# Sharing the gate product and its low-part split between the Pool and Vector engines in the second phase

A Trainium2 kernel in raw Bass, reviewed for correctness before it was run.

## The reference

~~~python
import numpy as np
import jax
import jax.numpy as jnp
def _softmax(x, axis=-1):
    return jax.nn.softmax(x, axis=axis)
def _gelu(x):
    return jax.nn.gelu(x, approximate=True)
def _silu(x):
    return jax.nn.silu(x)
def _sigmoid(x):
    return jax.nn.sigmoid(x)
def _layernorm(x, axis=-1, eps=1e-05):
    m = jnp.mean(x, axis=axis, keepdims=True)
    v = jnp.var(x, axis=axis, keepdims=True)
    return (x - m) / jnp.sqrt(v + eps)
def _scatter_add(tgt, idx, src, axis=0):
    return tgt.at[idx].add(src)
def _segment_sum(src, seg, n):
    return jax.ops.segment_sum(src, seg, n)
kernel_name = 'mk_decoder_preln_d1_seqx_r8_b1c0e4'
def setup_inputs(seed: int=0):
    np.random.seed(seed)
    _w = jnp.asarray
    def _rec_inputs():
        import jax
        import jax.numpy as jnp
        _rk = jax.random.key(seed)
        x = 7.22e-05 + 1 * jax.random.normal(jax.random.fold_in(_rk, 1), (16, 128, 256), jnp.float32)
        _lenS = 128 - jax.random.randint(jax.random.fold_in(_rk, 7), (16,), 0, max(1, 128 // 4) + 1, jnp.int32)
        _lenS2 = 128 - jax.random.randint(jax.random.fold_in(_rk, 8), (16,), 0, max(1, 128 // 4) + 1, jnp.int32)
        _ctx_2048P = jax.random.normal(jax.random.fold_in(_rk, 11), (16, 16, 256), jnp.float32)
        _ctx_2048c = jax.random.dirichlet(jax.random.fold_in(_rk, 511), 0.3 * jnp.ones((16,), jnp.float32), (16, 128))
        _ctx_2048t = jnp.einsum('bsk,bkd->bsd', _ctx_2048c, _ctx_2048P)
        _ctx_2048t = _ctx_2048t * jax.lax.rsqrt(jnp.mean(jnp.square(_ctx_2048t)) + 1e-12) * 0.953939
        ctx_2048 = 4.13588e-05 + 0.999923 * (_ctx_2048t + 0.3 * jax.random.normal(jax.random.fold_in(_rk, 611), (16, 128, 256), jnp.float32))
        return (x, ctx_2048)
    x, ctx_2048 = _rec_inputs()
    def _L0_attn_setup():
        import jax, jax.numpy as jnp
        import numpy as np
        D_MODEL = 256
        N_HEADS = 16
        D_HEAD = D_MODEL // N_HEADS
        WINDOW = 64
        SCALE = D_HEAD ** (-0.5)
        key = jax.random.key(seed)
        ks = jax.random.split(key, 5)
        B, S = (2, 512)
        x = jax.random.normal(ks[0], (B, S, D_MODEL), dtype=jnp.float32)
        W_qkv = jax.random.normal(ks[1], (D_MODEL, 3 * D_MODEL), dtype=jnp.float32) * D_MODEL ** (-0.5)
        b_qkv = jax.random.normal(ks[2], (3 * D_MODEL,), dtype=jnp.float32) * 0.02
        W_out = jax.random.normal(ks[3], (D_MODEL, D_MODEL), dtype=jnp.float32) * D_MODEL ** (-0.5)
        b_out = jax.random.normal(ks[4], (D_MODEL,), dtype=jnp.float32) * 0.02
        return {'x': x, 'W_qkv': W_qkv, 'b_qkv': b_qkv, 'W_out': W_out, 'b_out': b_out}
    _L0_attn_all = _L0_attn_setup()
    _L0_attn_in = {k: v for k, v in _L0_attn_all.items() if k in ('W_qkv', 'b_qkv', 'W_out', 'b_out')}
    del _L0_attn_all
    def _L0_xattn_setup():
        import jax, jax.numpy as jnp
        import numpy as np
        B, S, DIM, HD = (4, 128, 256, 128)
        H = DIM // HD
        GN_EPS = 0.001
        def _decay_masks(n_heads, seq_len):
            gam = 1.0 - 2.0 ** (-5.0 - jnp.arange(n_heads, dtype=jnp.float32))
            idx = jnp.arange(seq_len, dtype=jnp.float32)
            expo = idx[None, :] - idx[:, None]
            D = jnp.where(expo[None, :, :] <= 0, gam[:, None, None] ** expo[None, :, :], 0.0)
            return D / jnp.sqrt(D.sum(axis=-1))[:, None, :]
        key = jax.random.key(seed)
        ks = jax.random.split(key, 8)
        x = jax.random.normal(ks[0], (B, S, DIM), dtype=jnp.float32)
        k = jax.random.normal(ks[1], (B, S, DIM), dtype=jnp.float32)
        v = jax.random.normal(ks[2], (B, S, DIM), dtype=jnp.float32)
        Wh = jax.random.normal(ks[3], (H, HD, HD), dtype=jnp.float32) / np.sqrt(HD)
        wg_w = jax.random.normal(ks[4], (DIM, DIM), dtype=jnp.float32) / np.sqrt(DIM)
        wo_w = jax.random.normal(ks[5], (DIM, DIM), dtype=jnp.float32) / np.sqrt(DIM)
        gn_gamma = jnp.ones((DIM,), dtype=jnp.float32)
        gn_beta = jnp.zeros((DIM,), dtype=jnp.float32)
        return {'x': x, 'k': k, 'v': v, 'Wh': Wh, 'wg_w': wg_w, 'wo_w': wo_w, 'gn_gamma': gn_gamma, 'gn_beta': gn_beta}
    _L0_xattn_all = _L0_xattn_setup()
    _L0_xattn_in = {k: v for k, v in _L0_xattn_all.items() if k in ('Wh', 'wg_w', 'wo_w', 'gn_gamma', 'gn_beta')}
    del _L0_xattn_all
    def _L0_ffn_setup():
        import jax, jax.numpy as jnp
        import numpy as np
        DIM = 256
        N_EXPERTS = 8
        TOP_K = 2
        key = jax.random.key(seed)
        ks = jax.random.split(key, 5)
        x = jax.random.normal(ks[0], (4, 512, DIM), dtype=jnp.float32)
        W_up = jax.random.normal(ks[1], (DIM, DIM), dtype=jnp.float32) * (1.0 / np.sqrt(DIM))
        W_down = jax.random.normal(ks[2], (DIM, DIM), dtype=jnp.float32) * (1.0 / np.sqrt(DIM))
        W_gate = jax.random.normal(ks[3], (N_EXPERTS, DIM), dtype=jnp.float32) * (1.0 / np.sqrt(DIM))
        W_expert = jax.random.normal(ks[4], (DIM, DIM), dtype=jnp.float32) * (1.0 / np.sqrt(DIM))
        return {'x': x, 'W_up': W_up, 'W_down': W_down, 'W_gate': W_gate, 'W_expert': W_expert}
    _L0_ffn_all = _L0_ffn_setup()
    _L0_ffn_in = {k: v for k, v in _L0_ffn_all.items() if k in ('W_up', 'W_down', 'W_gate', 'W_expert')}
    del _L0_ffn_all
    return {'x': x, 'ctx_2048': ctx_2048, 'L0_attn_W_qkv': _L0_attn_in['W_qkv'], 'L0_attn_b_qkv': _L0_attn_in['b_qkv'], 'L0_attn_W_out': _L0_attn_in['W_out'], 'L0_attn_b_out': _L0_attn_in['b_out'], 'L0_xattn_Wh': _L0_xattn_in['Wh'], 'L0_xattn_wg_w': _L0_xattn_in['wg_w'], 'L0_xattn_wo_w': _L0_xattn_in['wo_w'], 'L0_xattn_gn_gamma': _L0_xattn_in['gn_gamma'], 'L0_xattn_gn_beta': _L0_xattn_in['gn_beta'], 'L0_ffn_W_up': _L0_ffn_in['W_up'], 'L0_ffn_W_down': _L0_ffn_in['W_down'], 'L0_ffn_W_gate': _L0_ffn_in['W_gate'], 'L0_ffn_W_expert': _L0_ffn_in['W_expert']}
def reference(x, ctx_2048, L0_attn_W_qkv, L0_attn_b_qkv, L0_attn_W_out, L0_attn_b_out, L0_xattn_Wh, L0_xattn_wg_w, L0_xattn_wo_w, L0_xattn_gn_gamma, L0_xattn_gn_beta, L0_ffn_W_up, L0_ffn_W_down, L0_ffn_W_gate, L0_ffn_W_expert):
    import jax
    import jax.numpy as jnp
    def _L0_attn_ref(x, W_qkv, b_qkv, W_out, b_out):
        import jax, jax.numpy as jnp
        import numpy as np
        D_MODEL = 256
        N_HEADS = 16
        D_HEAD = D_MODEL // N_HEADS
        WINDOW = 64
        SCALE = D_HEAD ** (-0.5)
        B, S, D = x.shape
        nb = S // WINDOW
        qkv = x @ W_qkv + b_qkv
        q, k, v = jnp.split(qkv, 3, axis=-1)
        def to_blocks(t):
            return t.reshape(B, nb, WINDOW, N_HEADS, D_HEAD).transpose(0, 3, 1, 2, 4)
        q, k, v = (to_blocks(q), to_blocks(k), to_blocks(v))
        scores = jnp.einsum('bhnqd,bhnkd->bhnqk', q, k) * SCALE
        causal = jnp.tril(jnp.ones((WINDOW, WINDOW), dtype=bool))
        scores = jnp.where(causal, scores, -jnp.inf)
        attn = jax.nn.softmax(scores, axis=-1)
        out = jnp.einsum('bhnqk,bhnkd->bhnqd', attn, v)
        out = out.transpose(0, 2, 3, 1, 4).reshape(B, S, D)
        return out @ W_out + b_out
    def _L0_xattn_ref(x, k, v, Wh, wg_w, wo_w, gn_gamma, gn_beta):
        import jax, jax.numpy as jnp
        import numpy as np
        B, S, DIM, HD = (4, 128, 256, 128)
        H = DIM // HD
        GN_EPS = 0.001
        def _decay_masks(n_heads, seq_len):
            gam = 1.0 - 2.0 ** (-5.0 - jnp.arange(n_heads, dtype=jnp.float32))
            idx = jnp.arange(seq_len, dtype=jnp.float32)
            expo = idx[None, :] - idx[:, None]
            D = jnp.where(expo[None, :, :] <= 0, gam[:, None, None] ** expo[None, :, :], 0.0)
            return D / jnp.sqrt(D.sum(axis=-1))[:, None, :]
        b, s, dim = x.shape
        h, hd, _ = Wh.shape
        xh = x.reshape(b, s, h, hd)
        kh = k.reshape(b, s, h, hd)
        vh = v.reshape(b, s, h, hd)
        Q = jnp.einsum('bshd,hde->bshe', xh, Wh)
        K = jnp.einsum('bshd,hde->bshe', kh, Wh)
        V = jnp.einsum('bshd,hde->bshe', vh, Wh)
        scores = jnp.einsum('bshe,bthe->bhst', Q, K) / jnp.sqrt(jnp.float32(hd))
        Dn = _decay_masks(h, s)
        masked = scores * Dn[None, :, :, :]
        A = jnp.maximum(jnp.abs(masked.sum(axis=0)), 1.0)
        O = jnp.einsum('hst,bthe->bshe', A, V).reshape(b, s, dim)
        mu = O.mean(axis=-1, keepdims=True)
        var = O.var(axis=-1, keepdims=True)
        Y = (O - mu) / jnp.sqrt(var + GN_EPS) * gn_gamma + gn_beta
        W = jax.nn.relu(x @ wg_w)
        return W * Y @ wo_w
    def _L0_ffn_ref(x, W_up, W_down, W_gate, W_expert):
        import jax, jax.numpy as jnp
        import numpy as np
        DIM = 256
        N_EXPERTS = 8
        TOP_K = 2
        logits = jnp.einsum('bsd,ed->bse', x, W_gate)
        routing_weights, selected_experts = jax.lax.top_k(logits, TOP_K)
        shared_out = jnp.einsum('bsd,od->bso', jax.nn.relu(jnp.einsum('bsd,od->bso', x, W_up)), W_down)
        rw = jax.nn.softmax(routing_weights, axis=-1)
        expert_out = jnp.einsum('bsd,do->bso', x, W_expert)
        moe_out = jnp.sum(rw, axis=-1, keepdims=True) * expert_out
        return shared_out + moe_out
    x = x + _L0_attn_ref(_layernorm(x, axis=-1), L0_attn_W_qkv, L0_attn_b_qkv, L0_attn_W_out, L0_attn_b_out)
    x = x + _L0_xattn_ref(_layernorm(x, axis=-1), ctx_2048, ctx_2048, L0_xattn_Wh, L0_xattn_wg_w, L0_xattn_wo_w, L0_xattn_gn_gamma, L0_xattn_gn_beta)
    x = x + _L0_ffn_ref(_layernorm(x, axis=-1), L0_ffn_W_up, L0_ffn_W_down, L0_ffn_W_gate, L0_ffn_W_expert)
    return x
_drawn_inputs = setup_inputs
def setup_inputs(seed=0):
    import zlib
    import numpy as np
    out = dict(_drawn_inputs(seed))
    spreads = {'L0_xattn_gn_gamma': (1.0, 0.2), 'L0_xattn_gn_beta': (0.0, 0.1)}
    factors = {'L0_attn_b_out': 3.044, 'L0_ffn_W_gate': 8.0}
    for name, (base, spread) in spreads.items():
        noise = np.random.default_rng([zlib.crc32(name.encode()), seed]).standard_normal(out[name].shape)
        drawn = base * np.exp(spread * noise) if base else spread * noise
        out[name] = jnp.asarray(drawn.astype(out[name].dtype))
    for name, factor in factors.items():
        out[name] = (out[name] * factor).astype(out[name].dtype)
    return out
~~~

## The kernel before

This version passed the check below.

Parts that the change does not touch are left out, as marked.

~~~python
from contextlib import ExitStack
import concourse.bass as bass
from concourse import mybir
ALU = mybir.AluOpType
ACT = mybir.ActivationFunctionType
F32 = mybir.dt.float32
F32R = mybir.dt.float32r
BF16 = mybir.dt.bfloat16
AX_X = mybir.AxisListType.X
P = 128
LN_EPS = 1e-5
GN_EPS = 1e-3
WINDOW = 64
HEADS = 16
DH = 16
ATT_SCALE = float(DH) ** -0.5
def kernel_body(nc, x, ctx_in, first_in, w_qkv, const_in, weights_in, mask_in, out):
    B, S, D = x.shape
    KT = D // P
    TPC = 2
    NC = B // TPC
    TOK = TPC * P
    NW = S // WINDOW
    HPH = HEADS // KT
    PAIRS = HEADS // 2
    VW = DH + 1
    W2 = KT * D
    E = weights_in.shape[1] // KT - 6 * D
    W_EX = KT * (D + E)
    STEPS = NC - 2
    PART = (3 * W2 + W_EX) // STEPS
    assert S == P and D == 2 * P and NW == 2 and PART * STEPS == 3 * W2 + W_EX
    with ExitStack() as ctx:
        def sb(name, shape, dt=F32):
            return ctx.enter_context(nc.sbuf_tensor(name, shape, dt))
        def pb(name):
            return ctx.enter_context(nc.psum_tensor(name, [P, 512], F32))
        def sem(name):
            return ctx.enter_context(nc.semaphore(name))
# ... lines 40 to 42 left out
        v_all = sb("v_all", [P, NC, KT, TOK])
        wT_all = sb("wT_all", [P, KT, NC, TOK])
        first_sb = sb("first_sb", [P, P + 2 * KT + HPH])
        wqkv_raw = sb("wqkv_raw", [P, KT, 3 * D])
# ... lines 47 to 85 left out
        on = sb("on", [P, TPC, D])
        yT = sb("yT", [P, KT, TOK])
        z_full = sb("z_full", [P, KT, TOK])
        zT = pair("zT", [P, KT, TOK])
        x2n = sb("x2n", [P, TPC, D])
        x2nT = pair("x2nT", [P, KT, TOK])
# ... lines 92 to 104 left out
        mask_sel = mask_sb[:, 0:P]
        mask = mask_sb[:, P:P + WINDOW]
        def part_of(packed, first, width):
            return tuple(p.rearrange("p a b -> p (a b)")[:, first:first + KT * width]
                         .rearrange("p (k n) -> p k n", k=KT) for p in (packed[0][:, :, :], packed[1][:, :, :]))
        wout = tuple(p[:, 0] for p in wag)
        wg = tuple(p[:, 1] for p in wag)
        wo = part_of(later, 0, D)
        wup = part_of(later, W2, D)
        wdn = part_of(later, 2 * W2, D)
        wex = part_of(later, 3 * W2, D + E)
        s_bank = [pb("s_bank0"), pb("s_bank1")]
        t_bank = [pb("t_bank0"), pb("t_bank1")]
        o_bank = pb("o_bank")
        g_bank = [pb("g_bank0"), pb("g_bank1")]
        c_bank = pb("c_bank")
        ld_x0, ld_x1, ld_x, ld_ctx, ld_ctx_all, ld_first, ld_wqkv, ld_mask, ld_const, ld_wag, ld_w = map(
            sem, "ld_x0 ld_x1 ld_x ld_ctx ld_ctx_all ld_first ld_wqkv ld_mask ld_const ld_wag ld_w".split())
        zeros_set, small_set, pool_const, first_keys = map(sem, "zeros_set small_set pool_const first_keys".split())
        wqkv_hi, wqkv_lo, wag_hi, wag_lo, later_hi, later_lo = map(
            sem, "wqkv_hi wqkv_lo wag_hi wag_lo later_hi later_lo".split())
        gram_ps, gram_sb_done, gram_hi, gram_lo = map(sem, "gram_ps gram_sb_done gram_hi gram_lo".split())
        hT_ps, k_ps, q_ps, v_ps, attT_ps, y_ps = map(sem, "hT_ps k_ps q_ps v_ps attT_ps y_ps".split())
        x1nT_ps, w_ps, qp_ps, vx_ps, sc_ps = map(sem, "x1nT_ps w_ps qp_ps vx_ps sc_ps".split())
        s_ps, pT_ps, pv_ps = map(sem, "s_ps pT_ps pv_ps".split())
        k_sb, q_sb, v_sb, x1_sb, w_sb, qp_sb, vx_sb = map(sem, "k_sb q_sb v_sb x1_sb w_sb qp_sb vx_sb".split())
        hT_hi, hT_lo, attT_hi, attT_lo, x1nT_hi, x1nT_lo = map(
            sem, "hT_hi hT_lo attT_hi attT_lo x1nT_hi x1nT_lo".split())
        max_sb, sub_sb, exp_sb, pT_sb, rsum_sb, att_sb = map(sem, "max_sb sub_sb exp_sb pT_sb rsum_sb att_sb".split())
        kh_dma = sem("kh_dma")
        ag1, pe1, ps1, hn_sb, xb_sb = map(sem, "ag1 pe1 ps1 hn_sb xb_sb".split())
        ag2, pe2, ps2, x1n_sb = map(sem, "ag2 pe2 ps2 x1n_sb".split())
        ag3, nm3, pe3, ps3, sh3, on_sb, on1_sb = map(sem, "ag3 nm3 pe3 ps3 sh3 on_sb on1_sb".split())
        ag4, nm4, pe4, ps4, sh4, x2n_sb = map(sem, "ag4 nm4 pe4 ps4 sh4 x2n_sb".split())
        dec_sb, abs_sb, aT_sb = map(sem, "dec_sb abs_sb aT_sb".split())
        o_ps, yT_ps, z_ps, x2nT_ps, up_ps, ex_ps, dn_ps = map(sem, "o_ps yT_ps z_ps x2nT_ps up_ps ex_ps dn_ps".split())
        yT_sb, z_sb, zT_hi, zT_lo, x2_sb = map(sem, "yT_sb z_sb zT_hi zT_lo x2_sb".split())
        x2nT_hi, x2nT_lo, uT_hi, uT_lo = map(sem, "x2nT_hi x2nT_lo uT_hi uT_lo".split())
        top_sb, ld_sb, es_sb, ed_sb, ei_sb, rw_sb, moe_sb, acc_sb, out_sb = map(
            sem, "top_sb ld_sb es_sb ed_sb ei_sb rw_sb moe_sb acc_sb out_sb".split())
        st_out = sem("st_out")
        out_dram = out.rearrange("(c t) s d -> s c t d", t=TPC)
        x_dram = x.rearrange("(c t) s d -> s c t d", t=TPC)
        def tiles(ap):
            return ap.rearrange("p (t d) -> p t d", t=TPC)
        def halves(bank, n=512):
            return bank[:, 0:n].rearrange("p (k n) -> p k n", k=KT)
        def z_of(c):
            if type(c) is int and c == 1:
                return moe[:, :, :], uT
            return z_full[:, :, :], zT
        UNITS = TPC * KT
        NK = HPH
        VX_BANKS = [g_bank[0], t_bank[1], g_bank[0], t_bank[1], g_bank[0], g_bank[0], s_bank[1], g_bank[1]]
        WAKE = 26
        DVE_BLOCKS, ACT_BLOCKS, POOL_BLOCKS = range(0, 5), range(5, 7), range(7, 8)
        EX_BANKS = (s_bank[1], g_bank[0])
        block = ctx.enter_context(nc.Block())
        @block.sync
        def _(sp):
            sp.dma_start(tiles(x_all[:, 0, :]), x_dram[:, 0]).then_inc(ld_x0, 16)
            sp.dma_start(wqkv_raw[:, :, :], w_qkv.rearrange("(k p) n -> p k n", p=P)).then_inc(ld_wqkv, 16)
            sp.dma_start(tiles(x_all[:, 1, :]), x_dram[:, 1]).then_inc(ld_x1, 16)
            sp.dma_start(mask_sb[:, :], mask_in).then_inc(ld_mask, 16)
            sp.dma_start(w_raw[:, 0:2 * W2], weights_in[:, 0:2 * W2]).then_inc(ld_wag, 16)
            sp.dma_start(x_all[:, 2:NC, :].rearrange("p c (t d) -> p c t d", t=TPC), x_dram[:, 2:NC]).then_inc(ld_x, 16)
            sp.dma_start(ctxT[:, :, :], ctx_in[0]).then_inc(ld_ctx, 16)
            def spread_keys(c):
                sp.wait_ge(k_sb, c + 1)
                sp.wait_ge(s_ps, UNITS * c)
                for h in range(HPH):
                    rows = slice(DH * h, DH * h + DH)
                    sp.dma_start(k_heads[rows, :, h, :], kT[rows, :, :]).then_inc(kh_dma, 16)
            sp.wait_ge(first_keys, HPH)
            spread_keys(1)
            sp.dma_start(w_raw[:, 2 * W2:], weights_in[:, 2 * W2:]).then_inc(ld_w, 16)
            sp.dma_start(v_all[:, :, :, :], ctx_in.rearrange("c p k n -> p c k n")).then_inc(ld_ctx_all, 16)
            with sp.Fori(1, NC - 1) as c:
                spread_keys(c + 1)
                sp.wait_ge(sc_ps, c)
                sp.dma_start(ctxT[:, :, :], ctx_in[c]).then_inc(ld_ctx, 16)
            with sp.Fori(0, NC) as c:
                sp.wait_ge(out_sb, c + 1)
                sp.dma_start(out_dram[:, c], tiles(x_all[:, c, :])).then_inc(st_out, 16)
            sp.wait_ge(st_out, 16 * NC)
        @block.gpsimd
        def _(pool):
            pool.memset(zeros[:, :], 0.0).then_inc(zeros_set, 1)
# ... lines 193 to 209 left out
            def split_later(s):
# ... lines 211 to 214 left out
                pool.tensor_tensor(later[1][:, s, :], raw, later[0][:, s, :].bitcast(F32),
                                   ALU.subtract).then_inc(later_lo, 1)
            norm1(0)
            pool.memset(v_pairs[:, :, :, :, :, :], 0.0).then_inc(pool_const, 1)
# ... lines 219 to 225 left out
            for h in POOL_BLOCKS:
                pool.tensor_tensor(k_heads[:, :, h, :], kT[:, :, :],
                                   head_rows[:, h:h + 1].unsqueeze(2).broadcast_to([P, KT, TOK]),
                                   ALU.mult).then_inc(first_keys, 1)
            norm1(1)
            pool.wait_ge(ld_wag, 16)
            def split_wag(m):
                raw = w_raw[:, m * W2:(m + 1) * W2].rearrange("p (k n) -> p k n", k=KT)
                pool.tensor_copy(wag[0][:, m], raw).then_inc(wag_hi, 1)
                pool.wait_ge(wag_hi, m + 1)
                pool.tensor_tensor(wag[1][:, m], raw, wag[0][:, m].bitcast(F32), ALU.subtract).then_inc(wag_lo, 1)
            split_wag(0)
            split_wag(1)
# ... lines 239 to 241 left out
            def attention(i, first, more):
                if more:
                    norm1(i + 2)
                if first:
# ... lines 246 to 248 left out
                    pool.tensor_tensor(gram[1][:, :, :], gram_sb[:, :, :], gram[0][:, :, :].bitcast(F32),
                                       ALU.subtract).then_inc(gram_lo, 1)
                if more:
                    split_later(i)
# ... lines 253 to 256 left out
                attention(i, False, True)
            attention(NC - 2, False, False)
            attention(NC - 1, False, False)
            def scale_and_shift(c, tensors, ag, nm, pe, ps, sh, eps):
                _, mv, ve, rs, neg_mean, shift = tensors
                pool.wait_ge(ag, TPC * (c + 1))
                if type(c) is not int or c > 0:
                    pool.wait_ge(sh, c)
                pool.tensor_tensor(neg_mean[:, :], mv[:, :, 0], minus_one[:, :], ALU.mult).then_inc(nm, 1)
                rsqrt(c, mv, ve, rs, ag, pe, ps, eps)
                pool.wait_ge(nm, c + 1)
                pool.wait_ge(ps, c + 1)
                pool.tensor_tensor(shift[:, :], neg_mean[:, :], rs[:, :], ALU.mult).then_inc(sh, 1)
            def norm3(c, which=0):
                scale_and_shift(c, norm_o[which], ag3, nm3, pe3, ps3, sh3, gn_eps)
            def z_lo(c):
                full, parts = z_of(c)
                pool.wait_ge(zT_hi, c + 1)
                pool.tensor_tensor(parts[1][:, :, :], full, parts[0][:, :, :].bitcast(F32),
                                   ALU.subtract).then_inc(zT_lo, 1)
            def norm4(c):
                if type(c) is not int or c > 0:
                    pool.wait_ge(x2n_sb, TPC * c)
                scale_and_shift(c, norm_x2, ag4, nm4, pe4, ps4, sh4, ln_eps)
            def add_moe(c):
                pool.wait_ge(moe_sb, TPC * (c + 1))
                pool.tensor_tensor(x_all[:, c, :], x_all[:, c, :], moe[:, :, :].rearrange("p t d -> p (t d)"),
                                   ALU.add).then_inc(acc_sb, 1)
            norm3(0)
            norm3(1, 1)
            z_lo(0)
            norm3(2)
            z_lo(1)
            norm4(0)
            norm3(3)
            norm4(1)
            z_lo(2)
            add_moe(0)
            with pool.Fori(2, NC - 2) as j:
                norm4(j)
                z_lo(j + 1)
                norm3(j + 2)
                add_moe(j - 1)
            norm4(NC - 2)
            z_lo(NC - 1)
            add_moe(NC - 3)
            norm4(NC - 1)
            add_moe(NC - 2)
            add_moe(NC - 1)
        @block.scalar
        def _(act):
            act.dma_start(first_sb[:, :], first_in).then_inc(ld_first, 16)
            act.dma_start(const_sb[:, :], const_in).then_inc(ld_const, 16)
            def copy_out(c, filled, bank, dst, done):
                act.wait_ge(filled, c + 1)
                act.activation(dst, halves(bank), ACT.Copy).then_inc(done, 1)
            def hT_out(c):
                copy_out(c, hT_ps, g_bank[0], hT[0][:, :, :], hT_hi)
            def k_out(c, bank):
                act.wait_ge(k_ps, c + 1)
                for k in range(KT):
                    last = act.activation(kT[:, k, :], halves(bank)[:, k, :], ACT.Identity,
                                          bias=bqk_sb[:, KT + k:KT + k + 1])
                last.then_inc(k_sb, 1)
            def q_out(c, bank):
                act.wait_ge(q_ps, c + 1)
                for k in range(KT):
                    last = act.activation(qT[:, k, :], halves(bank)[:, k, :], ACT.Identity,
                                          bias=bqk_sb[:, k:k + 1])
                last.then_inc(q_sb, 1)
            def exps(i, u):
                act.wait_ge(sub_sb, UNITS * i + u + 1)
                p = probs[u % 2]
                act.activation(p[:, :, :], p[:, :, :], ACT.Exp, scale=ATT_SCALE).then_inc(exp_sb, 1)
            def probsT_out(i, u):
                act.wait_ge(pT_ps, UNITS * i + u + 1)
                act.activation(probsT[u % 2][:, :], t_bank[u % 2][:, :], ACT.Copy).then_inc(pT_sb, 1)
            def gate_out(c, bank):
                act.wait_ge(w_ps, c + 1)
                act.activation(wT_all[:, :, c, :], halves(bank), ACT.Relu).then_inc(w_sb, 1)
            def attention(i, first, last):
                exps(i, 0)
# ... lines 339 to 356 left out
                    act.activation(gram_sb[:, :, :], halves(g_bank[1], KT * P), ACT.Copy).then_inc(gram_sb_done, 1)
                else:
                    copy_out(i - 1, qp_ps, t_bank[0], qpT[:, :, :], qp_sb)
                copy_out(i, attT_ps, s_bank[1], attT[0][:, :, :], attT_hi)
                if not first:
                    gate_out(i - 1, g_bank[1])
            act.wait_ge(ld_first, 16)
            act.wait_ge(ld_wqkv, 16)
            for m in (1, 0, 2):
                act.activation(wqkv[0][:, :, m * D:(m + 1) * D], wqkv_raw[:, :, m * D:(m + 1) * D],
                               ACT.Copy).then_inc(wqkv_hi, 1)
                if m == 1:
                    hT_out(0)
            k_out(0, g_bank[1])
            act.wait_ge(k_sb, 1)
            for h in ACT_BLOCKS:
                act.activation(k_heads[:, :, h, :], kT[:, :, :], ACT.Copy,
                               scale=head_rows[:, h:h + 1]).then_inc(first_keys, 1)
            q_out(0, g_bank[0])
            attention(0, True, False)
            with act.Fori(1, NC - 1) as i:
                attention(i, False, False)
            attention(NC - 1, False, True)
            def values_out(c):
                copy_out(c, vx_ps, VX_BANKS[c], v_all[:, c, :, :], vx_sb)
            values_out(0)
            values_out(1)
            copy_out(NC - 1, x1nT_ps, t_bank[0], x1nT[0][:, :, :], x1nT_hi)
            values_out(2)
            values_out(3)
            copy_out(NC - 1, qp_ps, s_bank[1], qpT[:, :, :], qp_sb)
            values_out(4)
            gate_out(NC - 1, s_bank[0])
            def y_out(c, bank=t_bank[0]):
                act.wait_ge(yT_ps, c + 1)
                if type(c) is not int or c > 0:
                    act.wait_ge(z_sb, KT * c)
                for k in range(KT):
                    act.activation(yT[:, k, :], halves(bank)[:, k, :], ACT.Identity,
                                   scale=gb_sb[:, k:k + 1], bias=gb_sb[:, KT + k:KT + k + 1]).then_inc(yT_sb, 1)
            def x2n_out(c):
                rs, shift = norm_x2[3], norm_x2[5]
                act.wait_ge(sh4, c + 1)
                if type(c) is not int or c > 0:
                    act.wait_ge(x2nT_ps, c)
                else:
                    act.wait_ge(yT_ps, 2)
                for t in range(TPC):
                    act.activation(x2n[:, t, :], x_all[:, c, t * D:(t + 1) * D], ACT.Identity,
                                   scale=rs[:, t:t + 1], bias=shift[:, t:t + 1]).then_inc(x2n_sb, 1)
            def on_out(c):
                rs, shift = norm_o[0][3], norm_o[0][5]
                act.wait_ge(sh3, c + 1)
                if type(c) is not int or c > 0:
                    act.wait_ge(yT_ps, c)
                for t in range(TPC):
                    act.activation(on[:, t, :], o_bank[:, t * D:(t + 1) * D], ACT.Identity,
                                   scale=rs[:, t:t + 1], bias=shift[:, t:t + 1]).then_inc(on_sb, 1)
            def z_hi(c):
                full, parts = z_of(c)
                if type(c) is not int or c > 1:
                    act.wait_ge(z_ps, c)
                act.wait_ge(z_sb, KT * (c + 1))
                act.activation(parts[0][:, :, :], full, ACT.Copy).then_inc(zT_hi, 1)
            def x2nT_out(c):
                copy_out(c, x2nT_ps, t_bank[1], x2nT[0][:, :, :], x2nT_hi)
            def u_out(c):
                act.wait_ge(up_ps, c + 1)
                act.activation(uT[0][:, :, :], halves(s_bank[0]), ACT.Relu).then_inc(uT_hi, 1)
            def exp_out(c):
                act.wait_ge(ld_sb, c + 1)
                act.activation(esec[:, :], ldiff[:, :], ACT.Exp).then_inc(es_sb, 1)
            def moe_out(c):
                act.wait_ge(rw_sb, c + 1)
                for t, bank in enumerate(EX_BANKS):
                    act.activation(moe[:, t, :], bank[:, 0:D], ACT.Copy, scale=rw[:, t:t + 1]).then_inc(moe_sb, 1)
            on_out(0)
            y_out(0)
            z_hi(0)
            y_out(1, s_bank[0])
            z_hi(1)
            on_out(2)
            y_out(2)
            x2n_out(0)
            z_hi(2)
            x2nT_out(0)
            u_out(0)
            x2n_out(1)
            exp_out(0)
            with act.Fori(2, NC - 1) as j:
                x2nT_out(j - 1)
                on_out(j + 1)
                moe_out(j - 2)
                u_out(j - 1)
                y_out(j + 1)
                x2n_out(j)
                exp_out(j - 1)
                z_hi(j + 1)
            x2nT_out(NC - 2)
# ... lines 456 to 465 left out
        def _(dve):
            def norm_stats(c, src, bn, mv, ag, source=None):
                dve.wait_ge(ld_x0, 16)
                if source is not None:
                    dve.wait_ge(source, c + 1)
                for t in range(TPC):
# ... lines 472 to 475 left out
            def normalize(c, src, dst, mv, rs, ps, done):
                dve.wait_ge(ps, c + 1)
                for t in range(TPC):
                    dve.tensor_scalar(dst[:, t, :], src(t), mv[:, t, 0:1], rs[:, t:t + 1],
                                      ALU.subtract, ALU.mult).then_inc(done, 1)
            def x_tile(c):
                return lambda t: x_all[:, c, t * D:(t + 1) * D]
            def lo_out(c, hi_done, bank, parts, done):
                dve.wait_ge(hi_done, c + 1)
                dve.tensor_tensor(parts[1][:, :, :], halves(bank), parts[0][:, :, :].bitcast(F32),
                                  ALU.subtract).then_inc(done, 1)
            def soften(i, u, started):
                bank = s_bank[u % 2][:, :].rearrange("p (h k) -> p h k", h=HPH)
                dve.wait_ge(s_ps, UNITS * i + u + 1)
                dve.tensor_reduce(rowmax[:, u % 2, :], bank, AX_X, ALU.max).then_inc(max_sb, 1)
                dve.wait_ge(max_sb, UNITS * i + u + 1)
                if started or u >= 2:
                    dve.wait_ge(pT_ps, UNITS * i + u - 1)
                dve.tensor_tensor(probs[u % 2][:, :, :], bank,
                                  rowmax[:, u % 2, :].unsqueeze(2).broadcast_to([P, HPH, WINDOW]),
                                  ALU.subtract).then_inc(sub_sb, 1)
            def v_out(c, bank):
                dve.wait_ge(v_ps, c + 1)
                if type(c) is not int or c > 0:
                    dve.wait_ge(pv_ps, UNITS * c)
                src = bank[:, :].rearrange("p (t j h d) -> p t j h d", t=TPC, h=2, d=DH)
# ... lines 502 to 510 left out
            def att_out(i, t):
# ... lines 512 to 515 left out
                dve.tensor_tensor(att[:, t, :].rearrange("p (h d) -> p h d", d=DH), o[:, :, 0:DH],
                                  rsum[:, t, :].unsqueeze(2).broadcast_to([P, HEADS, DH]),
                                  ALU.mult).then_inc(att_sb, 1)
            def norm1_stats(c):
                norm_stats(c, x_tile(c), bn1, mv1, ag1)
# ... lines 521 to 561 left out
            for n, m in enumerate((1, 0, 2)):
                dve.wait_ge(wqkv_hi, n + 1)
                at = slice(m * D, (m + 1) * D)
                dve.tensor_tensor(wqkv[1][:, :, at], wqkv_raw[:, :, at], wqkv[0][:, :, at].bitcast(F32),
                                  ALU.subtract).then_inc(wqkv_lo, 1)
                if m == 1:
                    lo_out(0, hT_hi, g_bank[0], hT, hT_lo)
            dve.wait_ge(ld_x1, 16)
            norm1_stats(1)
            dve.wait_ge(ld_first, 16)
            dve.wait_ge(k_sb, 1)
            for h in DVE_BLOCKS:
                dve.tensor_scalar(k_heads[:, :, h, :], kT[:, :, :], head_rows[:, h:h + 1], None,
                                  ALU.mult).then_inc(first_keys, 1)
            norm1(1)
            attention(0, True, True, False)
            with dve.Fori(1, NC - 2) as i:
                attention(i, False, True, False)
            attention(NC - 2, False, False, False)
            attention(NC - 1, False, False, True)
            norm2_stats(NC - 1)
            norm2(NC - 1)
            lo_out(NC - 1, x1nT_hi, t_bank[0], x1nT, x1nT_lo)
            dve.wait_ge(sc_ps, NC)
            dve.tensor_tensor(dec[:, :], c_bank[:, 0:KT * P], decay, ALU.mult).then_inc(dec_sb, 1)
            dve.wait_ge(dec_sb, 1)
            dve.scalar_tensor_tensor(out=dabs[:, :], in0=dec[:, :], scalar=-1.0, in1=dec[:, :],
                                     op0=ALU.mult, op1=ALU.max).then_inc(abs_sb, 1)
            dve.wait_ge(abs_sb, 1)
            dve.tensor_scalar(aT[:, :, :].rearrange("p k n -> p (k n)"), dabs[:, :], 1.0, None,
                              ALU.max).then_inc(aT_sb, 1)
            def o_stats(c, bank, which=0):
                bn, mv = norm_o[which][0:2]
                norm_stats(c, lambda t: bank[:, t * D:(t + 1) * D], bn, mv, ag3, o_ps)
            def x2_out(c, bank):
                dve.wait_ge(z_ps, c + 1)
                dve.tensor_tensor(x_all[:, c, :], bank[:, :], x_all[:, c, :], ALU.add).then_inc(x2_sb, 1)
                norm_stats(c, x_tile(c), norm_x2[0], norm_x2[1], ag4, x2_sb)
            def gate(c):
                full, _ = z_of(c)
                if type(c) is not int or c > 2:
                    dve.wait_ge(zT_lo, c)
                elif c == 2:
                    dve.wait_ge(zT_lo, 1)
                if type(c) is int and c == 1:
                    full = full.rearrange("p t d -> p (t d)").rearrange("p (k n) -> p k n", k=KT)
                for k in range(KT):
                    dve.wait_ge(yT_sb, KT * c + k + 1)
                    dve.tensor_tensor(full[:, k, :], yT[:, k, :], wT_all[:, k, c, :], ALU.mult).then_inc(z_sb, 1)
            def u_lo(c):
                dve.wait_ge(uT_hi, c + 1)
                dve.scalar_tensor_tensor(out=uT[1][:, :, :], in0=halves(s_bank[0]), scalar=0.0,
                                         in1=uT[0][:, :, :].bitcast(F32), op0=ALU.max,
                                         op1=ALU.subtract).then_inc(uT_lo, 1)
            def route(c):
                dve.wait_ge(ld_x0, 16)
                dve.wait_ge(ex_ps, c + 1)
                for t, bank in enumerate(EX_BANKS):
                    dve.max(top[:, t, :], bank[:, D:D + E]).then_inc(top_sb, 1)
                dve.wait_ge(top_sb, TPC * (c + 1))
                dve.tensor_tensor(ldiff[:, :], top[:, :, 1], top[:, :, 0], ALU.subtract).then_inc(ld_sb, 1)
            def weigh(c):
                dve.wait_ge(es_sb, c + 1)
                dve.tensor_scalar(eden[:, :], esec[:, :], 1.0, None, ALU.add).then_inc(ed_sb, 1)
                dve.wait_ge(ed_sb, c + 1)
                dve.reciprocal(einv[:, :], eden[:, :]).then_inc(ei_sb, 1)
                dve.wait_ge(ei_sb, c + 1)
                for t in range(TPC):
                    last = dve.scalar_tensor_tensor(out=rw[:, t:t + 1], in0=esec[:, t:t + 1], scalar=einv[:, t:t + 1],
                                                    in1=einv[:, t:t + 1], op0=ALU.mult, op1=ALU.add)
                last.then_inc(rw_sb, 1)
            def finish(c):
                dve.wait_ge(dn_ps, c + 1)
                dve.wait_ge(acc_sb, c + 1)
                dve.tensor_tensor(x_all[:, c, :], c_bank[:, :], x_all[:, c, :], ALU.add).then_inc(out_sb, 1)
            def second(j, head, tail, more, gated):
                if head:
                    lo_out(j - 1, x2nT_hi, t_bank[1], x2nT, x2nT_lo)
                if tail:
                    x2_out(j, g_bank[1])
                u_lo(j - 1)
                if gated:
                    gate(j + 1)
                finish(j - 2)
                route(j - 1)
                if more:
                    o_stats(j + 2, o_bank)
                weigh(j - 1)
            def values_out(c):
                dve.wait_ge(vx_ps, c + 1)
                dve.tensor_copy(v_all[:, c, :, :], halves(VX_BANKS[c])).then_inc(vx_sb, 1)
            o_stats(0, o_bank)
            o_stats(1, t_bank[1], 1)
            values_out(5)
            values_out(6)
            dve.wait_ge(ps3, 2)
            for t in range(TPC):
                dve.tensor_scalar(x2n[:, t, :], t_bank[1][:, t * D:(t + 1) * D], norm_o[1][1][:, t, 0:1],
                                  norm_o[1][3][:, t:t + 1], ALU.subtract, ALU.mult).then_inc(on1_sb, 1)
            values_out(7)
            gate(0)
            o_stats(2, o_bank)
            gate(1)
            x2_out(0, g_bank[1])
            gate(2)
            o_stats(3, o_bank)
            dve.wait_ge(sh4, 1)
            x2_out(1, s_bank[1])
            lo_out(0, x2nT_hi, t_bank[1], x2nT, x2nT_lo)
            u_lo(0)
            route(0)
            weigh(0)
            with dve.Fori(2, NC - 2) as j:
                second(j, True, True, True, True)
            second(NC - 2, True, True, False, True)
            second(NC - 1, True, True, False, False)
            second(NC, True, False, False, False)
            finish(NC - 1)
        @block.tensor
        def _(pe):
            def turn(bank, src, done):
                for k in range(KT):
                    for t in range(TPC):
                        last = pe.transpose(bank[:, k * TOK + t * P:k * TOK + t * P + P],
                                            src[:, t, k * P:(k + 1) * P], ident)
                last.then_inc(done, 1)
            def features(bank, w, col, srcT, done, lo=None, of=range(KT)):
                for wn, sn in ((0, 0), (1, 0), (0, 1)):
                    if sn == 1 and lo is not None:
                        pe.wait_ge(*lo)
                    for f in of:
                        for k in range(KT):
                            last = pe.matmul(bank[:, f * TOK:(f + 1) * TOK],
                                             w[wn][:, k, col + f * P:col + (f + 1) * P], srcT[sn][:, k, :],
                                             start=(f == wn == sn == k == 0), stop=(sn == 1 and k == KT - 1),
                                             skip_group_check=True)
                if f == KT - 1:
                    last.then_inc(done, 1)
            def tokens(banks, srcT, w, width, col, done, lo=None):
                for sn, wn in ((0, 0), (0, 1), (1, 0)):
                    if sn == 1 and lo is not None:
                        pe.wait_ge(*lo)
                    for t, (bank, at) in enumerate(banks):
                        for k in range(KT):
                            last = pe.matmul(bank[:, at:at + width], srcT[sn][:, k, t * P:(t + 1) * P],
                                             w[wn][:, k, col:col + width], start=(at == sn == wn == k == 0),
                                             stop=(sn == 1 and k == KT - 1), skip_group_check=True)
                last.then_inc(done, 1)
            def both(bank):
                return (bank, 0), (bank, D)
            def scores(i, u, started):
                t, k = divmod(u, KT)
                bank = s_bank[u % 2]
                if started or u >= 2:
                    pe.wait_ge(sub_sb, UNITS * i + u - 1)
                pe.matmul(bank[:, :], mask_sel, mask.unsqueeze(1).broadcast_to([P, HPH, WINDOW]),
# ... lines 718 to 730 left out
            def turn_probs(i, u, started):
                pe.wait_ge(exp_sb, UNITS * i + u + 1)
                if started or u >= 2:
                    pe.wait_ge(pT_sb, UNITS * i + u - 1)
                for j in range(HPH // 2):
# ... lines 736 to 738 left out
            def values(i, u, started):
                t, k = divmod(u, KT)
                pe.wait_ge(pT_sb, UNITS * i + u + 1)
                if u == 0:
                    pe.wait_ge(v_sb, i + 1)
                if k == 0 and (started or t):
                    pe.wait_ge(att_sb, TPC * i + t)
                for j in range(HPH // 2):
# ... lines 747 to 765 left out
            def cross_scores(c, src, loaded):
                pe.wait_ge(qp_sb, c + 1)
                if loaded is not None:
                    pe.wait_ge(loaded, 16 * (c + 1))
                for t in range(TPC):
# ... lines 771 to 775 left out
            def cross_values(c):
                if VX_BANKS[c] in VX_BANKS[:c]:
                    pe.wait_ge(vx_sb, max(b for b in range(c) if VX_BANKS[b] is VX_BANKS[c]) + 1)
                for h in range(KT):
                    for t in range(TPC):
# ... lines 781 to 891 left out
            def cross_out(c, bank=o_bank):
                if type(c) is not int or c > 1:
                    pe.wait_ge(on_sb, TPC * (c - 1))
                for h in range(KT):
# ... lines 896 to 898 left out
            def norm_turn(c):
                if type(c) is int and c == 0:
                    pe.wait_ge(on_sb, TPC)
                else:
                    pe.wait_ge(on_sb, TPC * c)
                    pe.wait_ge(yT_sb, KT * c)
                turn(t_bank[0], on, yT_ps)
            def second(j, head, tail, turns, more):
                if head:
                    pe.wait_ge(x2n_sb, TPC * j)
                    if type(j) is not int or j > 1:
                        pe.wait_ge(x2nT_lo, j - 1)
                    turn(t_bank[1], x2n, x2nT_ps)
                if tail:
                    pe.wait_ge(zT_hi, j + 1)
                    if type(j) is not int or j > 0:
                        pe.wait_ge(x2_sb, j)
                    tokens(both(g_bank[1]), zT, wo, D, 0, z_ps, (zT_lo, j + 1))
                if head:
                    pe.wait_ge(x2nT_hi, j)
                    if type(j) is not int or j > 1:
                        pe.wait_ge(uT_lo, j - 1)
                    features(s_bank[0], wup, 0, x2nT, up_ps, (x2nT_lo, j))
                if turns:
                    norm_turn(j + 1)
                if head:
                    if type(j) is not int or j > 1:
                        pe.wait_ge(moe_sb, TPC * (j - 1))
                    else:
                        pe.wait_ge(x2_sb, 2)
                    tokens([(bank, 0) for bank in EX_BANKS], x2nT, wex, D + E, 0, ex_ps)
                if more:
                    cross_out(j + 2)
                if head:
                    pe.wait_ge(uT_hi, j)
                    if type(j) is not int or j > 1:
                        pe.wait_ge(out_sb, j - 1)
                    tokens(both(c_bank), uT, wdn, D, 0, dn_ps, (uT_lo, j))
# ... lines 937 to 950 left out
            pe.wait_ge(vx_sb, NC)
            pe.wait_ge(zT_hi, 1)
            tokens(both(g_bank[1]), zT, wo, D, 0, z_ps, (zT_lo, 1))
            norm_turn(2)
            pe.wait_ge(zT_hi, 2)
            tokens(both(s_bank[1]), uT, wo, D, 0, z_ps, (zT_lo, 2))
            cross_out(3)
            second(1, True, False, False, False)
# ... lines 959 to 964 left out
def kernel(**inputs):
# ... lines 966 to 1012 left out
    args = [nc.dram_tensor(n, v.shape, _mybir.dt.from_np(v.dtype), kind="ExternalInput").ap()
            for n, v in arrays.items()]
    args.append(nc.dram_tensor("out_0_dram", a["x"].shape, _mybir.dt.from_np(a["x"].dtype),
# ... lines 1016 to 1020 left out
~~~

## The change

The change rebalances the second half of the decoder layer. From chunk 3 on, the gate product `yT * wT_all` is split by feature half: Pool computes half 0 and Vector computes half 1, each with its own semaphore (`z0_sb`, `z1_sb`). In return the `z_lo` subtraction moves from Pool to Vector for chunks 2 and up. Chunks 0 to 2 keep both gate halves on Vector, and `z_lo` for chunks 0 and 1 stays on Pool.

~~~diff
--- before.py
+++ after.py
@@ -137,9 +137,9 @@
         ag3, nm3, pe3, ps3, sh3, on_sb, on1_sb = map(sem, "ag3 nm3 pe3 ps3 sh3 on_sb on1_sb".split())
         ag4, nm4, pe4, ps4, sh4, x2n_sb = map(sem, "ag4 nm4 pe4 ps4 sh4 x2n_sb".split())
         dec_sb, abs_sb, aT_sb = map(sem, "dec_sb abs_sb aT_sb".split())
         o_ps, yT_ps, z_ps, x2nT_ps, up_ps, ex_ps, dn_ps = map(sem, "o_ps yT_ps z_ps x2nT_ps up_ps ex_ps dn_ps".split())
-        yT_sb, z_sb, zT_hi, zT_lo, x2_sb = map(sem, "yT_sb z_sb zT_hi zT_lo x2_sb".split())
+        yT_sb, z0_sb, z1_sb, zT_hi, zT_lo, x2_sb = map(sem, "yT_sb z0_sb z1_sb zT_hi zT_lo x2_sb".split())
         x2nT_hi, x2nT_lo, uT_hi, uT_lo = map(sem, "x2nT_hi x2nT_lo uT_hi uT_lo".split())
         top_sb, ld_sb, es_sb, ed_sb, ei_sb, rw_sb, moe_sb, acc_sb, out_sb = map(
             sem, "top_sb ld_sb es_sb ed_sb ei_sb rw_sb moe_sb acc_sb out_sb".split())
         st_out = sem("st_out")
@@ -152,8 +152,18 @@
         def z_of(c):
             if type(c) is int and c == 1:
                 return moe[:, :, :], uT
             return z_full[:, :, :], zT
+        def gate(engine, c, k):
+            full, _ = z_of(c)
+            if type(c) is not int or c > 2:
+                engine.wait_ge(zT_lo, c)
+            elif c == 2:
+                engine.wait_ge(zT_lo, 1)
+            if type(c) is int and c == 1:
+                full = full.rearrange("p t d -> p (t d)").rearrange("p (k n) -> p k n", k=KT)
+            engine.wait_ge(yT_sb, KT * c + k + 1)
+            engine.tensor_tensor(full[:, k, :], yT[:, k, :], wT_all[:, k, c, :], ALU.mult).then_inc((z0_sb, z1_sb)[k], 1)
         UNITS = TPC * KT
         NK = HPH
         VX_BANKS = [g_bank[0], t_bank[1], g_bank[0], t_bank[1], g_bank[0], g_bank[0], s_bank[1], g_bank[1]]
         WAKE = 26
@@ -289,17 +299,16 @@
             z_lo(1)
             norm4(0)
             norm3(3)
             norm4(1)
-            z_lo(2)
             add_moe(0)
             with pool.Fori(2, NC - 2) as j:
                 norm4(j)
-                z_lo(j + 1)
+                gate(pool, j + 1, 0)
                 norm3(j + 2)
                 add_moe(j - 1)
             norm4(NC - 2)
-            z_lo(NC - 1)
+            gate(pool, NC - 1, 0)
             add_moe(NC - 3)
             norm4(NC - 1)
             add_moe(NC - 2)
             add_moe(NC - 1)
@@ -389,9 +398,10 @@
             gate_out(NC - 1, s_bank[0])
             def y_out(c, bank=t_bank[0]):
                 act.wait_ge(yT_ps, c + 1)
                 if type(c) is not int or c > 0:
-                    act.wait_ge(z_sb, KT * c)
+                    act.wait_ge(z0_sb, c)
+                    act.wait_ge(z1_sb, c)
                 for k in range(KT):
                     act.activation(yT[:, k, :], halves(bank)[:, k, :], ACT.Identity,
                                    scale=gb_sb[:, k:k + 1], bias=gb_sb[:, KT + k:KT + k + 1]).then_inc(yT_sb, 1)
             def x2n_out(c):
@@ -415,9 +425,10 @@
             def z_hi(c):
                 full, parts = z_of(c)
                 if type(c) is not int or c > 1:
                     act.wait_ge(z_ps, c)
-                act.wait_ge(z_sb, KT * (c + 1))
+                act.wait_ge(z0_sb, c + 1)
+                act.wait_ge(z1_sb, c + 1)
                 act.activation(parts[0][:, :, :], full, ACT.Copy).then_inc(zT_hi, 1)
             def x2nT_out(c):
                 copy_out(c, x2nT_ps, t_bank[1], x2nT[0][:, :, :], x2nT_hi)
             def u_out(c):
@@ -596,19 +607,12 @@
             def x2_out(c, bank):
                 dve.wait_ge(z_ps, c + 1)
                 dve.tensor_tensor(x_all[:, c, :], bank[:, :], x_all[:, c, :], ALU.add).then_inc(x2_sb, 1)
                 norm_stats(c, x_tile(c), norm_x2[0], norm_x2[1], ag4, x2_sb)
-            def gate(c):
-                full, _ = z_of(c)
-                if type(c) is not int or c > 2:
-                    dve.wait_ge(zT_lo, c)
-                elif c == 2:
-                    dve.wait_ge(zT_lo, 1)
-                if type(c) is int and c == 1:
-                    full = full.rearrange("p t d -> p (t d)").rearrange("p (k n) -> p k n", k=KT)
-                for k in range(KT):
-                    dve.wait_ge(yT_sb, KT * c + k + 1)
-                    dve.tensor_tensor(full[:, k, :], yT[:, k, :], wT_all[:, k, c, :], ALU.mult).then_inc(z_sb, 1)
+            def z_lo(c):
+                dve.wait_ge(zT_hi, c + 1)
+                dve.tensor_tensor(zT[1][:, :, :], z_full[:, :, :], zT[0][:, :, :].bitcast(F32),
+                                  ALU.subtract).then_inc(zT_lo, 1)
             def u_lo(c):
                 dve.wait_ge(uT_hi, c + 1)
                 dve.scalar_tensor_tensor(out=uT[1][:, :, :], in0=halves(s_bank[0]), scalar=0.0,
                                          in1=uT[0][:, :, :].bitcast(F32), op0=ALU.max,
@@ -640,13 +644,15 @@
                 if tail:
                     x2_out(j, g_bank[1])
                 u_lo(j - 1)
                 if gated:
-                    gate(j + 1)
+                    gate(dve, j + 1, 1)
                 finish(j - 2)
                 route(j - 1)
                 if more:
                     o_stats(j + 2, o_bank)
+                if gated:
+                    z_lo(j + 1)
                 weigh(j - 1)
             def values_out(c):
                 dve.wait_ge(vx_ps, c + 1)
                 dve.tensor_copy(v_all[:, c, :, :], halves(VX_BANKS[c])).then_inc(vx_sb, 1)
@@ -658,17 +664,21 @@
             for t in range(TPC):
                 dve.tensor_scalar(x2n[:, t, :], t_bank[1][:, t * D:(t + 1) * D], norm_o[1][1][:, t, 0:1],
                                   norm_o[1][3][:, t:t + 1], ALU.subtract, ALU.mult).then_inc(on1_sb, 1)
             values_out(7)
-            gate(0)
+            gate(dve, 0, 0)
+            gate(dve, 0, 1)
             o_stats(2, o_bank)
-            gate(1)
+            gate(dve, 1, 0)
+            gate(dve, 1, 1)
             x2_out(0, g_bank[1])
-            gate(2)
+            gate(dve, 2, 0)
+            gate(dve, 2, 1)
             o_stats(3, o_bank)
             dve.wait_ge(sh4, 1)
             x2_out(1, s_bank[1])
             lo_out(0, x2nT_hi, t_bank[1], x2nT, x2nT_lo)
+            z_lo(2)
             u_lo(0)
             route(0)
             weigh(0)
             with dve.Fori(2, NC - 2) as j:
~~~

## The check

The check is the build for the chip, then a run in the instruction-level simulator with its race detector on. The run must end, and the outputs must be finite and agree with the reference within bounds. The ways it can end:

A. it passes
B. a data race: two accesses to the same memory (SBUF, PSUM or DRAM) that nothing orders, a PSUM bank conflict among them
C. a semaphore race: a wait that different increments can meet, or an increment or clear that is not ordered with a wait and can change what the wait sees
D. deadlock or hang: instructions wait on each other for ever, whether the build finds the cycle, the simulator stops, or the run times out
E. NaN or inf turns up in an output or on the way
F. wrong values: finite, but they differ from the reference by more than the check allows
G. a read of memory that was never written or still holds another tile's data, or an access out of bounds
H. the build refuses the kernel: no space, an operand or instruction that the hardware rules do not allow, or a check of the builder such as low-precision accumulation
I. the chip stops the program with an error

## The review, before the run

Sizes are NC = 8, KT = 2 and TPC = 2. The Pool and Vector loops run j = 2..5.

**Counts.** `z0_sb` gets three increments from Vector (c = 0..2) and five from Pool (`gate(pool, j + 1, 0)` gives c = 3..6, then c = 7), so 8. `z1_sb` gets 3 + 4 + 1 = 8 from Vector. `zT_lo` gets two from Pool, one from the Vector prologue, four from the loop and one from `second(NC - 2, ...)`, so 8. `second(NC - 1, ...)` has `gated` False and adds none. The old `KT * c` waits become `c` on both semaphores, which is equivalent.

**Semaphores with two producers.** Vector's third `zT_lo` increment must follow Pool's second. `z_lo(2)` waits `zT_hi` 3, `z_hi(2)` waits `z_ps` 2, and that matmul waited `zT_lo` 2, so it does. Pool's fourth `z0_sb` increment waits `zT_lo` 3, which follows `z_hi(2)`'s wait for `z0_sb` 3. No wait can be met by the wrong increment.

**`z_full`.** Pool and Vector write disjoint halves. `z_hi(c)` waits for both semaphores, and `z_lo(c)` waits for `zT_hi`. Both next gates wait `engine.wait_ge(zT_lo, c)`, so both readers have finished.

**`zT`.** `z_lo(c)` overwrites `zT[1]` only after `z_hi(c)`, which waited `z_ps` c, so PE has finished the previous chunk. `z_hi(c + 1)` overwrites `zT[0]` only after `z_ps` c + 1, and that matmul waited `zT_lo` c + 1.

**`yT` and `wT_all`.** `y_out(c)` waits for both gate semaphores. Pool's new read of `wT_all` follows `yT_sb`, which Scalar increments after all its `gate_out` writes. Vector relied on the same order before.

**Orderings that Pool's `z_lo` used to carry.** This place deserves the least trust. Formerly `zT_lo` j + 1 came after `norm4(j - 1)` in Pool order. It therefore protected `norm_x2`'s `mv` from Vector's next `x2_out(j)`.
- - For j = 2 the new `zT_lo` path proves only `sh4` 1, because `z_hi(2)` precedes `x2n_out(1)` on Scalar.
- Vector still runs `lo_out(1, ...)` before `x2_out(2)`. It waits `x2nT_hi` 2, which follows `x2n_out(1)` and its `sh4` 2 wait. `weigh(0)` gives the same order through `exp_out(0)`.
- For later j, `lo_out(j - 1, ...)` closes it again.
- Reuse of `moe` stays safe: `weigh(j - 1)` still follows `finish(j - 2)`, which waits `acc_sb` j - 1.
- `norm_o` is guarded through `on_sb` and `cross_out`, which are unchanged.

**Deadlock, trip j.** Vector now blocks in `z_lo(j + 1)` before `weigh(j - 1)`. It needs `z_hi(j + 1)`, which needs four things:
- - `z_ps` j + 1, from PE tail j, already consumed by `x2_out(j)` earlier in the trip.
- `z1_sb`, from Vector earlier in the trip.
- `z0_sb`, from Pool after `norm4(j)`, which needs only `x2_out(j)` and `x2n_out(j - 1)`.
- Scalar's earlier steps: `exp_out(j - 1)` needs `route(j - 1)`, which Vector runs before `z_lo`. `moe_out(j - 2)` needs `weigh(j - 2)` from the previous trip.

None of these needs `weigh(j - 1)`. Pool reaches `norm4(j)` after `add_moe(j - 2)`, which needs only that `moe_out`. PE's tail j needs `zT_lo` j + 1 from Vector's previous trip, or from the prologue for j = 2. In the prologue, `z_lo(2)` follows a wait for `x2nT_hi` 1, which Scalar produces after `z_hi(2)`. For j = 6, Pool runs `gate(pool, 7, 0)` before `add_moe(5)`, so `z_hi(7)` and then `weigh(5)` can proceed.

**Build.** Pool's gate touches only SBUF; the Trainium skill's GPSIMD page bars Pool from PSUM. Fp32 multiply and loop-indexed operands are already used on Pool. There are about 112 semaphores, one more than before. No tensor is added, and `zT[1]` keeps its dtype. The visible uses of `z_sb` are all replaced; the left-out lines are untouched.

**Numerics.** The products and subtractions are the same; only the engine differs.

Chances: A 91%, B 3%, C 2%, D 2%, E 0.3%, F 0.7%, G 0.3%, H 0.5%, I 0.2%.

Forecast: A

## The result

The version passed the check.

## Why

The run passed. The printed lines account for this at the places traced below.

**Semaphores that pass from one producer to another.** `z0_sb` gets increments 1 to 3 from Vector and 4 to 8 from Pool. The fourth, Pool's first, is `gate(pool, 3, 0)`, which waits `zT_lo` 3. That increment is Vector's `z_lo(2)`, which waits `zT_hi` 3, and `z_hi(2)` on Scalar waited `act.wait_ge(z0_sb, c + 1)` with c = 2. `zT_lo` gets increments 1 and 2 from Pool and 3 to 8 from Vector. Vector's first waits `zT_hi` 3, `z_hi(2)` waits `act.wait_ge(z_ps, c)`, and the matmul that makes `z_ps` 2 waited `(zT_lo, 2)`. So every increment is ordered with those of the other engine. Vector's own order gives the same: `x2_out(1, s_bank[1])`, which waits `z_ps` 2, stands before `z_lo(2)`.

**`z_full` with two writers.** Both gates call `engine.wait_ge(zT_lo, c)` for c above 2. For chunk c this proves that `z_lo(c - 1)` has read `z_full`, and `z_lo(c - 1)` itself followed `z_hi(c - 1)`. `z_hi` waits for both `z0_sb` and `z1_sb`. With only one of the two, Scalar could read a half that is still being written.

**Statistics that Pool's old `z_lo` helped to guard.** `norm4(j - 1)` reads `norm_x2`'s `mv`, and `x2_out(j)` overwrites it. In front of it, `lo_out(j - 1, x2nT_hi, ...)` waits `x2nT_hi` j. That follows PE's transpose, which waited `x2n_sb` TPC * j, and `x2n_out(j - 1)` waited `sh4` j. The chain holds for every trip and does not need `z_lo` on Pool.

**Progress.** From the gate on, the trip in Vector order is `gate(dve, j + 1, 1)`, `finish`, `route(j - 1)`, `o_stats`, `z_lo(j + 1)`, `weigh(j - 1)`. Scalar's `z_hi(j + 1)` stands behind `exp_out(j - 1)`, which waits for `ld_sb` from `route(j - 1)`. That increment precedes `z_lo` on Vector. Had `z_lo(j + 1)` stood before `route(j - 1)`, Vector would wait for `zT_hi` while Scalar waited for a `route` later in Vector's order: a hang. Had it stood before the gate, `z_hi` would lack `z1_sb`. After the slot chosen, only `weigh(j - 1)` remains, and what it feeds, `moe_out(j - 1)`, comes after `z_hi(j + 1)` on Scalar. These slips were not run.

**Chunk 1 in borrowed buffers.** Its product sits in `moe` and the split parts in `uT`. Pool still does `z_lo(1)`, and PE's `tokens(both(s_bank[1]), uT, ...)` waits `(zT_lo, 2)` before `second(1, ...)`. That call makes the `up_ps` and `ex_ps` that lead to the next writes of `uT` and `moe`.

**Not settled.** No time is shown, so whether the new balance is faster is open. The bodies left out, such as `rsqrt` and the rest of `cross_out`, are vouched for only by the pass. Whether a single shared `z_sb` would have passed was not run.

## On a chip

The pass shows order and values in the simulator, not the time on a chip. The Trainium skill's page "SBUF — State Buffer" says that a Vector instruction with two SBUF inputs and a GpSimd instruction that reads SBUF exclude each other, so Pool's gate and Vector's gate or `z_lo` may wait for one another there. That would cost time and not correctness; no chip run is shown.

## The review in hindsight

The forecast was right. The step that decided it was the deadlock trace: the review put `z_hi(j + 1)` in Scalar's order, saw that `exp_out(j - 1)` stands in front of it, and found that "Vector runs" `route(j - 1)` "before `z_lo`". It then followed Pool's gate back to `norm4(j)` and checked the tail at j = 6.

It also asked what order the moved `z_lo` used to carry and found the `lo_out` chain to `sh4`. That is the right question for work taken off an engine.

One small gap: it closed the reuse of `moe` only by `acc_sb`, and did not trace chunk 1, where `z_of` lends `moe` and `uT` to the gate product. PE's `(zT_lo, 2)` wait before `second(1, ...)` closes this, so nothing turned on it.

## What to carry to other kernels

When work moves from one engine to another, list the orders that its old place in the queue gave for free, and find for each a wait that still holds. When a semaphore's increments pass from one engine to another, show that no wait can be met by different increments: here the new engine's first increment depends on the old engine's last. For a wait newly put into an in-order queue, walk the producer's queue back to it and check that nothing there needs an instruction that comes after the wait.
